# Start-up and first-slot order of the context, value and score work moved across four engines

A Trainium2 kernel in raw Bass, reviewed for correctness before it was run.

## The reference

~~~python
import numpy as np
import jax
import jax.numpy as jnp
def _softmax(x, axis=-1):
    return jax.nn.softmax(x, axis=axis)
def _gelu(x):
    return jax.nn.gelu(x, approximate=True)
def _silu(x):
    return jax.nn.silu(x)
def _sigmoid(x):
    return jax.nn.sigmoid(x)
def _layernorm(x, axis=-1, eps=1e-05):
    m = jnp.mean(x, axis=axis, keepdims=True)
    v = jnp.var(x, axis=axis, keepdims=True)
    return (x - m) / jnp.sqrt(v + eps)
def _scatter_add(tgt, idx, src, axis=0):
    return tgt.at[idx].add(src)
def _segment_sum(src, seg, n):
    return jax.ops.segment_sum(src, seg, n)
kernel_name = 'mk_xattn_seq_d1_seqx_r2_d48443'
def setup_inputs(seed: int=0):
    np.random.seed(seed)
    _w = jnp.asarray
    def _rec_inputs():
        import jax
        import jax.numpy as jnp
        _rk = jax.random.key(seed)
        x = -0.000125 + 0.9999 * jax.random.normal(jax.random.fold_in(_rk, 1), (16, 512, 512), jnp.float32)
        _lenS = 512 - jax.random.randint(jax.random.fold_in(_rk, 7), (16,), 0, max(1, 512 // 4) + 1, jnp.int32)
        _lenS2 = 120 - jax.random.randint(jax.random.fold_in(_rk, 8), (16,), 0, max(1, 120 // 4) + 1, jnp.int32)
        _ctx_512P = jax.random.normal(jax.random.fold_in(_rk, 11), (16, 16, 256), jnp.float32)
        _ctx_512c = jax.random.dirichlet(jax.random.fold_in(_rk, 511), 0.3 * jnp.ones((16,), jnp.float32), (16, 120))
        _ctx_512t = jnp.einsum('bsk,bkd->bsd', _ctx_512c, _ctx_512P)
        _ctx_512t = _ctx_512t * jax.lax.rsqrt(jnp.mean(jnp.square(_ctx_512t)) + 1e-12) * 0.953939
        ctx_512 = 0.000227908 + 0.99994 * (_ctx_512t + 0.3 * jax.random.normal(jax.random.fold_in(_rk, 611), (16, 120, 256), jnp.float32))
        return (x, ctx_512)
    x, ctx_512 = _rec_inputs()
    def _L0_xattn_setup():
        import jax, jax.numpy as jnp
        import numpy as np
        B, T, E = (8, 2048, 512)
        M, L = (128, 256)
        EPS = 1e-06
        key = jax.random.key(seed)
        ks = jax.random.split(key, 5)
        return {'emb': jax.random.normal(ks[0], (B, T, E), dtype=jnp.float32), 'latent': jax.random.normal(ks[1], (B, M, L), dtype=jnp.float32), 'Wq': jax.random.normal(ks[2], (E, E), dtype=jnp.float32) * (1.0 / np.sqrt(E)), 'bq': jnp.zeros((E,), dtype=jnp.float32), 'Wk': jax.random.normal(ks[3], (L, E), dtype=jnp.float32) * (1.0 / np.sqrt(L)), 'bk': jnp.zeros((E,), dtype=jnp.float32), 'Wv': jax.random.normal(ks[4], (L, E), dtype=jnp.float32) * (1.0 / np.sqrt(L)), 'bv': jnp.zeros((E,), dtype=jnp.float32), 'gamma': jnp.ones((E,), dtype=jnp.float32), 'beta': jnp.zeros((E,), dtype=jnp.float32)}
    _L0_xattn_all = _L0_xattn_setup()
    _L0_xattn_in = {k: v for k, v in _L0_xattn_all.items() if k in ('Wq', 'bq', 'Wk', 'bk', 'Wv', 'bv', 'gamma', 'beta')}
    del _L0_xattn_all
    return {'x': x, 'ctx_512': ctx_512, 'L0_xattn_Wq': _L0_xattn_in['Wq'], 'L0_xattn_bq': _L0_xattn_in['bq'], 'L0_xattn_Wk': _L0_xattn_in['Wk'], 'L0_xattn_bk': _L0_xattn_in['bk'], 'L0_xattn_Wv': _L0_xattn_in['Wv'], 'L0_xattn_bv': _L0_xattn_in['bv'], 'L0_xattn_gamma': _L0_xattn_in['gamma'], 'L0_xattn_beta': _L0_xattn_in['beta']}
def reference(x, ctx_512, L0_xattn_Wq, L0_xattn_bq, L0_xattn_Wk, L0_xattn_bk, L0_xattn_Wv, L0_xattn_bv, L0_xattn_gamma, L0_xattn_beta):
    import jax
    import jax.numpy as jnp
    def _L0_xattn_ref(emb, latent, Wq, bq, Wk, bk, Wv, bv, gamma, beta):
        import jax, jax.numpy as jnp
        import numpy as np
        B, T, E = (8, 2048, 512)
        M, L = (128, 256)
        EPS = 1e-06
        q = jnp.einsum('bte,ef->btf', emb, Wq) + bq
        k = jnp.einsum('bml,le->bme', latent, Wk) + bk
        v = jnp.einsum('bml,le->bme', latent, Wv) + bv
        scale = 1.0 / jnp.sqrt(jnp.asarray(E, dtype=q.dtype))
        w = jnp.einsum('bte,bme->btm', q, k) * scale
        w = jax.nn.softmax(w, axis=1)
        pred = jnp.einsum('btm,bme->bte', w, v)
        x = pred + emb
        mu = jnp.mean(x, axis=-1, keepdims=True)
        var = jnp.var(x, axis=-1, keepdims=True)
        return (x - mu) * jax.lax.rsqrt(var + EPS) * gamma + beta
    x = _L0_xattn_ref(x, ctx_512, L0_xattn_Wq, L0_xattn_bq, L0_xattn_Wk, L0_xattn_bk, L0_xattn_Wv, L0_xattn_bv, L0_xattn_gamma, L0_xattn_beta)
    return x
_drawn_inputs = setup_inputs
def setup_inputs(seed=0):
    import zlib
    import numpy as np
    out = dict(_drawn_inputs(seed))
    spreads = {'L0_xattn_bq': (0.0, 0.8),
     'L0_xattn_bk': (0.0, 0.572),
     'L0_xattn_bv': (0.0, 0.306),
     'L0_xattn_gamma': (1.0, 0.2),
     'L0_xattn_beta': (0.0, 0.1)}
    factors = {}
    for name, (base, spread) in spreads.items():
        noise = np.random.default_rng([zlib.crc32(name.encode()), seed]).standard_normal(out[name].shape)
        drawn = base * np.exp(spread * noise) if base else spread * noise
        out[name] = jnp.asarray(drawn.astype(out[name].dtype))
    for name, factor in factors.items():
        out[name] = (out[name] * factor).astype(out[name].dtype)
    return out
~~~

## The kernel before

This version passed the check below.

Parts that the change does not touch are left out, as marked.

~~~python
from contextlib import ExitStack
import concourse.bass as bass
from concourse import mybir
P = 128
F32 = mybir.dt.float32
F16 = mybir.dt.float16
I32 = mybir.dt.int32
ALU = mybir.AluOpType
ACT = mybir.ActivationFunctionType
AX = mybir.AxisListType
EPS = 1e-6
RING = 4
LOOP_FROM = 2
POOL_J = 3
LAST_POOL_J = (2, 2, 1)
SQUARE_J = 2
PROB_SCALE = 2.0 ** 15
HIGH, LOW = 0, 1
PASSES = ((HIGH, HIGH), (HIGH, LOW), (LOW, HIGH))
EXPONENT_MASK = 0x7F800000
SCALE_FIELD = 127 + 127 + 14
BACK_FIELD = 14
LEAST_BOUND = 2.0 ** -100
CTX_PARTS = 4
WK, WQ, WV = CTX_PARTS, CTX_PARTS + 1, CTX_PARTS + 2
def cross_attention(nc, x, ctx_in, Wq, bq, Wk, bk, Wv, bv, gamma, beta, out):
    B, T, E = x.shape
    _, M, L = ctx_in.shape
    RJ = T // P
    EC = E // P
    FC = Wq.shape[1] // P
    LC = L // P
    SCALE = float(E) ** -0.5
    assert T == RJ * P and E == EC * P and L == LC * P and M <= P and EC * M + 1 <= 512
    assert LC == 2 and FC == 4 and EC == 4 and B * L <= 2 * RJ * E
    with ExitStack() as stack:
        def sb(name, shape, dt=F32):
            return stack.enter_context(nc.sbuf_tensor(name, shape, dt))
        def bank(name, shape, dt=F32):
            return stack.enter_context(nc.psum_tensor(name, shape, dt))
        def sem(name):
            return stack.enter_context(nc.semaphore(name))
        ident = sb("ident", [P, P])
        wq_nat = sb("wq_nat", [P, EC, E])
        wk_nat = sb("wk_nat", [P, LC, E])
        wqT = sb("wqT", [P, FC, E])
        wkT = sb("wkT", [P, FC, L])
        wv = sb("wv", [P, LC, E])
        wv_part = sb("wv_part", [P, 2, LC, E], F16)
        qk_part = sb("qk_part", [P, 2, LC, E], F16)
        w_part = sb("w_part", [P, 2, LC], F16)
        bq_all = sb("bq_all", [P, E])
        bk_all = sb("bk_all", [P, E])
        bv_all = sb("bv_all", [P, E])
        gamma_all = sb("gamma_all", [P, E])
        beta_all = sb("beta_all", [P, E])
        junk = sb("junk", [P, EC + LC + 1, E])
        act_junk = sb("act_junk", [P, B * L + LC * E], F16)
        act_warm = sb("act_warm", [P, RJ])
        u_col = sb("u_col", [P, EC])
        w_col = sb("w_col", [P, LC])
        d_col = sb("d_col", [P, 1])
        own_bound = sb("own_bound", [P, 7])
# ... lines 64 to 75 left out
        ctx_nat = sb("ctx_nat", [M, RING, L])
        ctxT = sb("ctxT", [P, 2, 2, LC, M], F16)
        xbuf = sb("xbuf", [P, RING, RJ, E])
        obuf = sb("obuf", [P, 2, RJ, E])
        xT = sb("xT", [P, EC, T])
        gT = sb("gT", [P, 2, EC, M])
        c_key = sb("c_key", [M, 2, 1])
        probs = sb("probs", [M, T])
        prob_part = sb("prob_part", [M, 2, T], F16)
        v_scaled = sb("v_scaled", [M, 2, E])
        v_part = sb("v_part", [M, 2, 2, E], F16)
        s_max = sb("s_max", [M, 1])
        s_neg = sb("s_neg", [M, 1])
# ... lines 89 to 111 left out
        y_ps = (pv_ps[0], pv_ps[1], v_ps, pv_ps[0])
        ctxT_v = ctx_ps[:, 0:LC * M].rearrange("p (c m) -> p c m", m=M)
        g_v = g_ps[:, 0:EC * M].rearrange("p (c m) -> p c m", m=M)
        ckey_v = g_ps[0:M, EC * M:EC * M + 1]
        ctx_all = obuf[0:M].rearrange("m q j e -> m (q j e)")[:, 0:B * L]
        ident_set = sem("ident_set")
# ... lines 118 to 123 left out
        bv_in = sem("bv_in")
        norm_in = sem("norm_in")
        ctx_loaded = [sem(f"ctx_loaded{k}") for k in range(RING)]
        x_in = [sem(f"x_in{k}") for k in range(RING)]
# ... lines 128 to 144 left out
        ctx_high = sem("ctx_high")
        ctx_low = sem("ctx_low")
        v_done = sem("v_done")
        v_copied = sem("v_copied")
        g_done = sem("g_done")
        g_copied = sem("g_copied")
# ... lines 151 to 158 left out
        prob_low = sem("prob_low")
        v_high = sem("v_high")
        v_low = sem("v_low")
        pv_done = sem("pv_done")
        y_done = sem("y_done")
        stats_done = sem("stats_done")
# ... lines 165 to 188 left out
        def is_in(s, low, high):
            return low <= s < high if isinstance(s, int) else True
        def obuf_fills(k, r):
            return 16 * (r * (RING // 2) + (k - 2) // 2 + 1)
        def is_slot(s, which):
            return isinstance(s, int) and s == which
        def pool_share(s):
            return LAST_POOL_J[s - B + 1] if isinstance(s, int) and s >= B - 1 else POOL_J
        def moved(s):
            return sum(POOL_J - share for share in LAST_POOL_J[:s - B + 1]) if isinstance(s, int) and s >= B else 0
        block = stack.enter_context(nc.Block())
        @block.sync
        def _(sp):
            def load_x(b, k):
                sp.dma_start(xbuf[:, k], x[bass.ds(b, 1)].rearrange("o (p j) e -> p (o j) e", j=RJ))\
                    .then_inc(x_in[k], 16)
            def load_ctx(b, k):
                sp.dma_start(ctx_nat[:, k], ctx_in[bass.ds(b, 1)].rearrange("o m l -> m (o l)"))\
                    .then_inc(ctx_loaded[k], 16)
            sp.dma_start(wk_nat[:], Wk.rearrange("(c p) f -> p c f", p=P)).then_inc(wk_in, 16)
            sp.dma_start(wq_nat[:], Wq.rearrange("(c p) f -> p c f", p=P)).then_inc(wq_in, 16)
            all_v = ctx_all.rearrange("m (b l) -> m b l", l=L)
            for h in range(2):
                sp.dma_start(all_v[:, h * B // 2:(h + 1) * B // 2],
                             ctx_in[h * B // 2:(h + 1) * B // 2].rearrange("b m l -> m b l"))\
                    .then_inc(ctx_all_in[h], 16)
            load_ctx(0, 0)
            sp.dma_start(wv[:], Wv.rearrange("(c p) e -> p c e", p=P)).then_inc(wv_in, 16)
            load_ctx(1, 1)
            load_x(0, 0)
            sp.dma_start(bv_all[:], bv.partition_broadcast(P)).then_inc(bv_in, 16)
            def slot(s, k, r):
                if is_in(s, 2, B - 2):
                    sp.wait_ge(ctx_turned, s - 1)
                if is_in(s, 0, B - 2):
                    load_ctx(s + 2, (k + 2) % RING)
                if is_in(s, 3, B - 1):
                    sp.wait_ge(norm_done, POOL_J * (s - 2))
                    sp.wait_ge(dve_gamma, (RJ - POOL_J) * (s - 2))
                if is_in(s, 0, B - 1):
                    load_x(s + 1, (k + 1) % RING)
                if is_slot(s, 0):
                    sp.dma_start(gamma_all[:], gamma.partition_broadcast(P)).then_inc(norm_in, 16)
                    sp.dma_start(beta_all[:], beta.partition_broadcast(P)).then_inc(norm_in, 16)
                if is_in(s, 3, B + 2):
                    sp.wait_ge(pool_out, s - 2)
# ... lines 235 to 246 left out
        def _(pe):
# ... lines 248 to 253 left out
            for h, ps in enumerate((ctx_ps, v_ps)):
                for f in range(2 * h, 2 * h + 2):
                    for c in range(LC):
                        col = (f - 2 * h) * L + c * P
                        mm = pe.transpose(ps[:, col:col + P], wk_nat[:, c, f * P:(f + 1) * P], ident[:])
# ... lines 259 to 262 left out
            def turn_wq(f):
                if f >= 2:
                    pe.wait_ge(wT_copied, 2 + f - 1)
                for c in range(EC):
                    mm = pe.transpose(xT_ps[f % 2][:, c, :], wq_nat[:, c, f * P:(f + 1) * P], ident[:])
                mm.then_inc(wT_turned, 1)
            def multiply_qk(f):
                pe.wait_ge(wT_copied, 2 + f + 1)
                for c in range(LC):
                    mm = pe.matmul(qk_ps[c][:], wkT[:, f, c * P:(c + 1) * P], wqT[:, f, :],
                                   start=(f == 0), stop=(f == FC - 1))
                    if f == FC - 1:
                        mm.then_inc(qk_done, 1)
            def turn_ctx(b, k, r):
                if is_in(b, 1, B):
                    pe.wait_ge(ctx_low, b)
                pe.wait_ge(ctx_loaded[k], 16 * (r + 1))
                for c in range(LC):
                    mm = pe.transpose(ctxT_v[:, c, :], ctx_nat[:, k, c * P:(c + 1) * P], ident[0:M, 0:M])
                mm.then_inc(ctx_turned, 1)
            def context_v(b, k):
                pe.wait_ge(ctx_low, b + 1)
                if is_in(b, 1, B):
                    pe.wait_ge(v_copied, b)
                if is_in(b, 3, B):
                    pe.wait_ge(y_done, RJ * (b - 3) + 3)
                steps = [(c, *parts) for c in range(LC) for parts in PASSES]
                for n, (c, of_ctx, of_w) in enumerate(steps):
                    mm = pe.matmul(v_ps[0:M, :], ctxT[:, k % 2, of_ctx, c, :], wv_part[:, of_w, c, :],
                                   start=(n == 0), stop=(n == len(steps) - 1))
                mm.then_inc(v_done, 1)
            def context_g(b, k, half):
                if half == 0 and is_in(b, 1, B):
                    pe.wait_ge(g_copied, 5 * b)
                steps = [(c, *parts) for c in range(LC) for parts in PASSES]
                for e in range(half * EC // 2, (half + 1) * EC // 2):
                    for n, (c, of_w, of_ctx) in enumerate(steps):
                        pe.matmul(g_v[:, e, :], qk_part[:, of_w, c, e * P:(e + 1) * P],
# ... lines 301 to 306 left out
            def turn_x(s, k, e):
                if is_in(s, 1, B) or e >= 2:
                    pe.wait_ge(xT_copied, EC * s + e - 1)
                for j in range(RJ):
                    mm = pe.transpose(xT_ps[e % 2][:, j, :], xbuf[:, k, j, e * P:(e + 1) * P], ident[:])
                mm.then_inc(xT_turned, 1)
            def product(b, k, j):
                if j == 0 and is_in(b, 1, B):
                    pe.wait_ge(y_done, RJ * b)
                if j == 2 and is_in(b, 0, B - 2):
                    pe.wait_ge(v_copied, b + 3)
                if j == 3:
                    pe.wait_ge(y_done, RJ * b + 1)
                for n, (of_p, of_v) in enumerate(PASSES):
                    if j == 0 and n == len(PASSES) - 1:
                        pe.wait_ge(prob_low, b + 1)
                    mm = pe.matmul(y_ps[j][:], prob_part[:, of_p, j * P:(j + 1) * P], v_part[:, k % 2, of_v, :],
                                   start=(n == 0), stop=(n == len(PASSES) - 1))
                mm.then_inc(pv_done, 1)
            def scores(s, k):
                for e in range(EC):
                    pe.wait_ge(g_copied, 5 * s + e + 1)
                    pe.wait_ge(xT_copied, EC * s + e + 1)
                    mm = pe.matmul(s_ps[0:M, :], gT[:, k % 2, e, :], xT[:, e, :],
                                   start=(e == 0), stop=(e == EC - 1))
                mm.then_inc(scores_done, 1)
            turn_wq(0)
# ... lines 334 to 337 left out
            pe.wait_ge(wT_copied, 1)
            turn_ctx(0, 0, 0)
            turn_wq(3)
            multiply_qk(2)
            multiply_qk(3)
            keep_warm(14, pv_ps[0])
            pe.wait_ge(wT_copied, 2 + FC)
            pe.wait_ge(x_in[0], 16)
            turn_x(0, 0, 0)
            turn_x(0, 0, 1)
            pe.wait_ge(high_split, 2)
            pe.wait_ge(low_split, 2)
            pe.wait_ge(ctx_low, 1)
            context_g(0, 0, 0)
            context_g(0, 0, 1)
            turn_x(0, 0, 2)
            turn_x(0, 0, 3)
            turn_ctx(1, 1, 0)
            scores(0, 0)
            pe.wait_ge(high_split, 3)
            pe.wait_ge(low_split, 3)
            context_v(0, 0)
            pe.wait_ge(ctx_low, 2)
            context_g(1, 1, 0)
            context_g(1, 1, 1)
            context_v(1, 1)
            turn_ctx(2, 2, 0)
            def slot(s, k, r):
                if is_slot(s, 0):
                    return
                main, last = is_in(s, 0, B), is_in(s, 1, B + 1)
                more = is_in(s, 0, B - 1)
                k1 = (k + 1) % RING
                if main:
                    pe.wait_ge(x_in[k], 16 * (r + 1))
                    turn_x(s, k, 0)
                    turn_x(s, k, 1)
                if more:
                    context_v(s + 1, k1)
                if main:
                    turn_x(s, k, 2)
                    turn_x(s, k, 3)
                if more:
                    context_g(s + 1, k1, 0)
                    context_g(s + 1, k1, 1)
                if is_slot(s, B):
                    pe.wait_ge(y_done, RJ * (B - 1))
                    keep_warm(26, pv_ps[0])
                if last:
                    pe.wait_ge(v_low, s)
                    pe.wait_ge(prob_high, s)
                    product(s - 1, k + 1, 0)
                    product(s - 1, k + 1, 1)
                    product(s - 1, k + 1, 2)
                if is_in(s, 0, B - 2):
                    turn_ctx(s + 2, (k + 2) % RING, r + (k + 2) // RING)
                if last:
                    product(s - 1, k + 1, 3)
                if main:
                    scores(s, k)
            slots(pe, slot)
        @block.scalar
        def _(act):
            act.dma_start(bq_all[:], bq.partition_broadcast(P)).then_inc(bqk_in, 16)
            act.dma_start(bk_all[:], bk.partition_broadcast(P)).then_inc(bqk_in, 16)
            act.wait_ge(constants_set, 3)
            act.activation(act_warm[:], eps_all[:], ACT.Copy)
            act.wait_ge(wT_turned, 1)
            act.activation(wkT[:, 0:2, :], ctx_ps[:].rearrange("p (f l) -> p f l", l=L), ACT.Copy)\
                .then_inc(wT_copied, 1)
            act.wait_ge(wT_turned, 2)
            act.activation(wkT[:, 2:4, :], v_ps[:].rearrange("p (f l) -> p f l", l=L), ACT.Copy)\
                .then_inc(wT_copied, 1)
            act.wait_ge(bound_cleared, 1)
            act.activation(act_junk[:, B * L:B * L + LC * E].rearrange("p (c e) -> p c e", e=E), wk_nat[:], ACT.Abs,
                           accum_out=own_bound[:, WK:WK + 1]).then_inc(act_bounds, 1)
            part = B * L // CTX_PARTS
            def copy_wqT(f):
                act.wait_ge(wT_turned, 3 + f)
                act.activation(wqT[:, f, :].rearrange("p (c q) -> p c q", q=P), xT_ps[f % 2][:], ACT.Copy)\
                    .then_inc(wT_copied, 1)
            def sum_ctx(h):
# ... lines 420 to 429 left out
            act.wait_ge(scales_done, 1)
            def ctx_to_high(b, k):
                act.wait_ge(ctx_turned, b + 1)
                if is_in(b, 2, B):
                    act.wait_ge(g_done, b - 1)
                act.activation(ctxT[:, k % 2, HIGH], ctxT_v, ACT.Copy, scale=scale[:, 0:1]).then_inc(ctx_high, 1)
            def copy_xT(s, e):
                act.wait_ge(xT_turned, EC * s + e + 1)
                act.activation(xT[:, e, :].rearrange("p (j q) -> p j q", q=P), xT_ps[e % 2][:], ACT.Copy)\
                    .then_inc(xT_copied, 1)
            def copy_g(b, k):
                act.wait_ge(g_done, b + 1)
                for e in range(EC):
                    act.activation(gT[:, k % 2, e, :], g_v[:, e, :], ACT.Identity, scale=back_g[:],
                                   bias=u_col[:, e:e + 1]).then_inc(g_copied, 1)
                if is_in(b, 2, B):
                    act.wait_ge(bias_done, b - 1)
                act.activation(c_key[:, k % 2], ckey_v, ACT.Identity, scale=back_g[0:M, :], bias=d_col[0:M, :])\
                    .then_inc(g_copied, 1)
            ctx_to_high(0, 0)
            for c in range(LC):
                act.wait_ge(qk_done, c + 1)
                act.activation(qk_part[:, HIGH, c, :], (g_ps, s_ps)[c][:], ACT.Copy, scale=scale[:, 1:2])\
                    .then_inc(high_split, 1)
            copy_xT(0, 0)
            copy_xT(0, 1)
            act.wait_ge(back_done, 1)
            act.wait_ge(dots_done, LC + 1 + EC)
            copy_g(0, 0)
            copy_xT(0, 2)
            copy_xT(0, 3)
            act.wait_ge(scales_done, 2)
            act.activation(wv_part[:, HIGH], wv[:], ACT.Copy, scale=scale[:, 2:3]).then_inc(high_split, 1)
            ctx_to_high(1, 1)
            def slot(s, k, r):
                kb, kn = (k - 1) % RING, (k - 2) % RING
                main = is_in(s, 1, B)
                if is_in(s, 0, B):
                    act.wait_ge(v_copied, s + 1)
                    if is_in(s, 2, B):
                        act.wait_ge(pv_done, RJ * (s - 1))
                    act.activation(v_part[:, k % 2, HIGH], v_scaled[:, k % 2], ACT.Copy).then_inc(v_high, 1)
                if main:
                    copy_xT(s, 0)
                    copy_xT(s, 1)
                if is_in(s, 1, B + 1):
                    act.wait_ge(bias_done, s)
                    act.activation(probs[:], s_ps[0:M, :], ACT.Exp, bias=s_bias[:], scale=SCALE,
                                   accum_out=s_sum[:]).then_inc(probs_done, 1)
                    act.wait_ge(by_done, s)
                    act.activation(prob_part[:, HIGH], probs[:], ACT.Copy, scale=s_by[:]).then_inc(prob_high, 1)
                if main:
                    copy_xT(s, 2)
                    copy_xT(s, 3)
                if is_in(s, 2, B + 2):
                    act.wait_ge(shift_done, s - 1)
                    act.wait_ge(obuf_free[k % 2], obuf_fills(k, r))
                    for j in range(pool_share(s)):
                        act.activation(obuf[:, k % 2, j, :], xbuf[:, kn, j, :], ACT.Identity,
                                       bias=shift[:, j:j + 1], scale=rstd[:, j:j + 1]).then_inc(norm_done, 1)
                if is_in(s, 1, B - 2):
                    ctx_to_high(s + 2, k + 2)
                if is_in(s, 0, B - 1):
                    copy_g(s + 1, k + 1)
                if is_slot(s, 0):
                    ctx_to_high(s + 2, k + 2)
                if is_in(s, 1, B + 1):
                    act.wait_ge(sums_negated, s)
                    for j in range(RJ if is_slot(s, B) else SQUARE_J):
                        if is_slot(s, B) and j:
                            act.wait_ge(sums_negated, s + j)
                        act.activation(square_junk[:, j], xbuf[:, kb, j, :], ACT.Square, bias=neg_mean[:, j:j + 1],
                                       accum_out=square_sum[:, j:j + 1]).then_inc(squares_done, 1)
            slots(act, slot)
        @block.vector
        def _(dve):
            dve.memset(own_bound[:], 0.0).then_inc(bound_cleared, 1)
            dve.memset(minus_half[:], -0.5).then_inc(constants_set, 1)
            dve.memset(eps_all[:], EPS).then_inc(constants_set, 1)
            dve.memset(one_over_e[:], 1.0 / E).then_inc(constants_set, 1)
            def largest(out_, in_):
                dve.tensor_reduce(out_, in_, AX.X, ALU.max, apply_absolute_value=True).then_inc(dve_bounds, 1)
            def dot(n, in_, bias_row, out_):
                dve.scalar_tensor_tensor(junk[:, n], in_, 1.0, bias_row[:], ALU.mult, ALU.mult, accum_out=out_)\
                    .then_inc(dots_done, 1)
            dve.wait_ge(bqk_in, 2 * 16)
            largest(bq_bound[:], bq_all[:])
            dot(LC + EC, bk_all[:], bq_all, d_col[:])
            dve.wait_ge(wk_in, 16)
            for c in range(LC):
                dot(c, wk_nat[:, c], bq_all, w_col[:, c:c + 1])
            dve.wait_ge(wq_in, 16)
            dve.wait_ge(bound_cleared, 1)
            largest(own_bound[:, WQ:WQ + 1], wq_nat[:].rearrange("p c e -> p (c e)"))
            dot(LC, wq_nat[:, 0], bk_all, u_col[:, 0:1])
            dve.wait_ge(ctx_all_in[1], 16)
            dve.tensor_reduce(own_bound[0:M, CTX_PARTS - 1:CTX_PARTS], ctx_all[:, (CTX_PARTS - 1) * B * L // CTX_PARTS:],
                              AX.X, ALU.add, apply_absolute_value=True).then_inc(dve_bounds, 1)
            dve.wait_ge(wv_in, 16)
            step = 0
            def scales(instruction):
                nonlocal step
                step += 1
                instruction.then_inc(scales_step, 1)
                dve.wait_ge(scales_step, step)
            def exact_scales(low, high):
                scales(dve.tensor_scalar(bound[:, low:high], bound[:, low:high], LEAST_BOUND, None, ALU.max))
                scales(dve.tensor_scalar(field[:, low:high].bitcast(I32), bound[:, low:high].bitcast(I32),
                                         EXPONENT_MASK, None, ALU.bitwise_and))
                dve.tensor_scalar(scale[:, low:high].bitcast(I32), field[:, low:high].bitcast(I32), -1.0,
                                  float(SCALE_FIELD << 23), ALU.mult, ALU.add).then_inc(scales_done, 1)
                scales(dve.tensor_scalar(back[:, low:high].bitcast(I32), field[:, low:high].bitcast(I32),
                                         float(BACK_FIELD << 23), None, ALU.subtract))
            dve.wait_ge(dve_bounds, 3)
            dve.wait_ge(max_bounds, 1)
# ... lines 545 to 549 left out
            dve.wait_ge(scales_done, 1)
            dve.wait_ge(dots_done, LC + 1)
            scales(dve.tensor_scalar(w_part[:, HIGH], w_col[:], scale[:, 1:2], None, ALU.mult))
            dve.scalar_tensor_tensor(w_part[:, LOW], w_col[:], scale[:, 1:2], w_part[:, HIGH],
                                     ALU.mult, ALU.subtract)
            def low_part(out_, in_, by, high, n):
                dve.wait_ge(high_split, n)
                dve.scalar_tensor_tensor(out_, in_, by, high, ALU.mult, ALU.subtract).then_inc(low_split, 1)
            def ctx_to_low(b, k):
                dve.wait_ge(ctx_high, b + 1)
                dve.scalar_tensor_tensor(ctxT[:, k % 2, LOW], ctxT_v, scale[:, 0:1], ctxT[:, k % 2, HIGH],
                                         ALU.mult, ALU.subtract).then_inc(ctx_low, 1)
            ctx_to_low(0, 0)
            low_part(qk_part[:, LOW, 0, :], g_ps[:], scale[:, 1:2], qk_part[:, HIGH, 0, :], 1)
            low_part(qk_part[:, LOW, 1, :], s_ps[:], scale[:, 1:2], qk_part[:, HIGH, 1, :], 2)
            dve.wait_ge(wv_in, 16)
            largest(own_bound[:, WV:WV + 1], wv[:].rearrange("p c e -> p (c e)"))
            for c in range(1, EC):
                dot(LC + c, wq_nat[:, c], bk_all, u_col[:, c:c + 1])
            dve.wait_ge(max_bounds, 2)
            scales(dve.tensor_copy(bound[:, 2:3], max_bound[:, WV:WV + 1]))
            exact_scales(2, 3)
            dve.wait_ge(scales_done, 2)
            dve.tensor_tensor(back_v[:], back[:, 0:1], back[:, 2:3], ALU.mult).then_inc(back_done, 1)
            low_part(wv_part[:, LOW], wv[:], scale[:, 2:3], wv_part[:, HIGH], 3)
            dve.wait_ge(bv_in, 16)
            largest(bv_bound[:], bv_all[:])
            dve.wait_ge(back_done, 2)
            dve.wait_ge(dve_bounds, 5)
            scales(dve.scalar_tensor_tensor(bound[:, 3:4], bound[:, 0:1], bound[:, 2:3], bv_bound[:],
                                            ALU.mult, ALU.add))
            exact_scales(3, 4)
            dve.wait_ge(scales_done, 3)
            dve.tensor_tensor(onto_v[:], back_v[:], scale[:, 3:4], ALU.mult)
            dve.tensor_scalar(back_y[:], back[:, 3:4], 1.0 / PROB_SCALE, None, ALU.mult)
            scales(dve.tensor_scalar(bv_scaled[:], bv_all[:], scale[:, 3:4], None, ALU.mult))
            def copy_v(b, k):
                dve.wait_ge(v_done, b + 1)
                if is_in(b, 2, B):
                    dve.wait_ge(v_low, b - 1)
                dve.scalar_tensor_tensor(v_scaled[:, k % 2], v_ps[0:M, :], onto_v[0:M, :], bv_scaled[0:M, :],
                                         ALU.mult, ALU.add).then_inc(v_copied, 1)
            ctx_to_low(1, 1)
            copy_v(0, 0)
            def slot(s, k, r):
                kb, kn = (k - 1) % RING, (k - 2) % RING
                softmax, finish = is_in(s, 1, B + 1), is_in(s, 2, B + 2)
                groups = range(pool_share(s), RJ)
                def probs_to_low():
                    dve.wait_ge(prob_high, s)
                    dve.scalar_tensor_tensor(prob_part[:, LOW], probs[:], s_by[:], prob_part[:, HIGH],
                                             ALU.mult, ALU.subtract).then_inc(prob_low, 1)
                if softmax:
                    dve.wait_ge(g_copied, 5 * s)
                    dve.wait_ge(scores_done, s)
                    dve.tensor_reduce(s_max[:], s_ps[0:M, :], AX.X, ALU.max).then_inc(max_done, 1)
                    dve.wait_ge(max_done, s)
                    dve.tensor_scalar(s_neg[:], s_max[:], c_key[:, (k + 1) % 2], -SCALE, ALU.add, ALU.mult)\
                        .then_inc(neg_done, 1)
                    dve.wait_ge(neg_done, s)
                    dve.tensor_scalar(s_bias[:], c_key[:, (k + 1) % 2], SCALE, s_neg[:], ALU.mult, ALU.add)\
                        .then_inc(bias_done, 1)
                late = is_slot(s, B - 1) or is_slot(s, B)
                def center(j):
                    if is_slot(s, B + 1):
                        dve.wait_ge(sums_negated, B - 1 + RJ)
                    else:
                        dve.wait_ge(aggr_done, (RJ - SQUARE_J) * (s - 1))
                        dve.wait_ge(mean_negated, s - 1)
                    dve.wait_ge(obuf_free[k % 2], obuf_fills(k, r))
                    if j < RJ - 1 or is_slot(s, B + 1):
                        by, op = neg_mean[:, j:j + 1], ALU.add
                    else:
                        by, op = mean_var[:, j, 0:1], ALU.subtract
                    dve.scalar_tensor_tensor(obuf[:, k % 2, j, :], xbuf[:, kn, j, :], by, gamma_all[:], op, ALU.mult)\
                        .then_inc(dve_gamma, 1)
                def rescale(j):
                    dve.wait_ge(rstd_done, s if is_slot(s, B + 1) and j >= 2 else s - 1)
                    dve.wait_ge(dve_gamma, (RJ - POOL_J) * (s - 2) + moved(s) + j - groups[0] + 1)
                    done = dve.scalar_tensor_tensor(obuf[:, k % 2, j, :], obuf[:, k % 2, j, :],
                                                    rstd[:, j:j + 1], beta_all[:], ALU.mult, ALU.add)
                    if not is_in(s, 2, B + 1):
                        done.then_inc(tail_out[j], 1)
                    elif j == RJ - 1:
                        done.then_inc(dve_out, 1)
                if is_slot(s, 1):
                    copy_v(1, 1)
                    ctx_to_low(2, 2)
                    dve.wait_ge(norm_in, 2 * 16)
                if finish:
                    center(groups[0])
                    if not late:
                        for j in groups[1:]:
                            center(j)
                if softmax:
                    dve.wait_ge(probs_done, s)
                    dve.reciprocal(s_rec[:], s_sum[:]).then_inc(rec_done, 1)
                    dve.wait_ge(rec_done, s)
                    dve.tensor_scalar(s_by[:], s_rec[:], PROB_SCALE, None, ALU.mult).then_inc(by_done, 1)
                if finish:
                    if late:
                        for j in groups[1:]:
                            center(j)
                    if late:
                        probs_to_low()
                    for j in groups[0:1] if late else groups:
                        rescale(j)
                if softmax and not late:
                    probs_to_low()
                if is_in(s, 1, B - 1):
                    copy_v(s + 1, k + 1)
                def residual(j):
                    dve.wait_ge(pv_done, RJ * (s - 1) + j + 1)
                    dve.scalar_tensor_tensor(xbuf[:, kb, j, :], y_ps[j][:], back_y[:], xbuf[:, kb, j, :], ALU.mult,
                                             ALU.add, accum_out=y_sum[:, j:j + 1] if j < SQUARE_J or is_slot(s, B) else None)\
                        .then_inc(y_done, 1)
                def statistics(j):
                    dve.wait_ge(y_done, RJ * (s - 1) + j + 1)
                    dve.bn_stats(stats[:, j, :], xbuf[:, kb, j, :]).then_inc(stats_done, 1)
                if softmax:
                    if is_in(s, 2, B + 1):
                        dve.wait_ge(shift_done, s - 1)
                    residual(0)
                    residual(1)
                if is_in(s, 1, B - 2):
                    ctx_to_low(s + 2, k + 2)
                if is_slot(s, B):
                    for j in range(RJ):
                        if j >= 2:
                            residual(j)
                        for done in (j - 1,) if 0 < j < RJ - 1 else (j - 1, j) if j == RJ - 1 else ():
                            dve.wait_ge(y_done, RJ * (B - 1) + done + 1)
                            dve.tensor_scalar(neg_mean[:, done:done + 1], y_sum[:, done:done + 1], -1.0 / E, None,
                                              ALU.mult).then_inc(sums_negated, 1)
                    for j in groups[1:]:
                        rescale(j)
                elif softmax:
                    residual(2)
                    dve.wait_ge(y_done, RJ * (s - 1) + SQUARE_J)
# ... lines 689 to 705 left out
        def _(pool):
# ... lines 707 to 719 left out
            pool.wait_ge(constants_set, 3)
            pool.wait_ge(norm_in, 2 * 16)
            def slot(s, k, r):
                share = pool_share(s)
                if is_in(s, 0, B):
                    pool.wait_ge(v_high, s + 1)
                    pool.tensor_tensor(v_part[:, k % 2, LOW], v_scaled[:, k % 2], v_part[:, k % 2, HIGH],
                                       ALU.subtract).then_inc(v_low, 1)
                if is_in(s, 2, B + 2):
# ... lines 729 to 733 left out
                    if is_in(s, 2, B + 1):
                        pool.tensor_tensor(obuf[:, k % 2, 0:share, :], obuf[:, k % 2, 0:share, :],
                                           beta_all[:].unsqueeze(1).broadcast_to([P, share, E]), ALU.add)\
                            .then_inc(pool_out, 1)
                    else:
                        for j in range(share):
                            pool.tensor_tensor(obuf[:, k % 2, j, :], obuf[:, k % 2, j, :], beta_all[:], ALU.add)\
                                .then_inc(tail_out[j], 1)
                if is_slot(s, B):
                    for turn, j in enumerate((0, 2)):
                        two = slice(j, j + 2)
# ... lines 745 to 754 left out
                        if j == 0:
                            pool.wait_ge(rstd_done, B)
                            pool.tensor_tensor(shift[:, 0:1], neg_mean[:, 0:1], rstd[:, 0:1], ALU.mult)\
                                .then_inc(shift_done, 1)
                elif is_in(s, 1, B + 1):
                    pool.wait_ge(squares_done, SQUARE_J * s)
                    pool.tensor_tensor(square_mean[:, 0:SQUARE_J], square_sum[:, 0:SQUARE_J],
# ... lines 762 to 777 left out
INPUTS = ["x", "ctx_512", "L0_xattn_Wq", "L0_xattn_bq", "L0_xattn_Wk", "L0_xattn_bk", "L0_xattn_Wv",
          "L0_xattn_bv", "L0_xattn_gamma", "L0_xattn_beta"]
def kernel(**inputs):
# ... lines 781 to 785 left out
    for name in INPUTS:
        a = np.ascontiguousarray(inputs[name])
        arrays[f"in_{name}"] = a
        args.append(nc.dram_tensor(f"in_{name}", a.shape, mybir.dt.from_np(a.dtype), kind="ExternalInput").ap())
    out = nc.dram_tensor("out", arrays["in_x"].shape, F32, kind="ExternalOutput").ap()
# ... lines 791 to 794 left out
~~~

## The change

The change shortens the path to the first softmax. The batch 0 context is loaded earlier, and the key-side work for batches 0 and 1 (context split, `context_g`, and scores for batch 0 only) runs ahead of the value-side work, which needs the late Wv scales. The value work (`context_v`, `copy_v`, `v_to_high`) for batches 0 and 1 now stands in slot 1, apart from `context_v(0, 0)`, which stays in PE's start-up code. From slot 2 on, the steady schedule stays as it was.

~~~diff
--- before.py
+++ after.py
@@ -206,14 +206,14 @@
                 sp.dma_start(ctx_nat[:, k], ctx_in[bass.ds(b, 1)].rearrange("o m l -> m (o l)"))\
                     .then_inc(ctx_loaded[k], 16)
             sp.dma_start(wk_nat[:], Wk.rearrange("(c p) f -> p c f", p=P)).then_inc(wk_in, 16)
             sp.dma_start(wq_nat[:], Wq.rearrange("(c p) f -> p c f", p=P)).then_inc(wq_in, 16)
+            load_ctx(0, 0)
             all_v = ctx_all.rearrange("m (b l) -> m b l", l=L)
             for h in range(2):
                 sp.dma_start(all_v[:, h * B // 2:(h + 1) * B // 2],
                              ctx_in[h * B // 2:(h + 1) * B // 2].rearrange("b m l -> m b l"))\
                     .then_inc(ctx_all_in[h], 16)
-            load_ctx(0, 0)
             sp.dma_start(wv[:], Wv.rearrange("(c p) e -> p c e", p=P)).then_inc(wv_in, 16)
             load_ctx(1, 1)
             load_x(0, 0)
             sp.dma_start(bv_all[:], bv.partition_broadcast(P)).then_inc(bv_in, 16)
@@ -353,16 +353,15 @@
             turn_x(0, 0, 2)
             turn_x(0, 0, 3)
             turn_ctx(1, 1, 0)
             scores(0, 0)
+            pe.wait_ge(ctx_low, 2)
+            context_g(1, 1, 0)
+            context_g(1, 1, 1)
+            turn_ctx(2, 2, 0)
             pe.wait_ge(high_split, 3)
             pe.wait_ge(low_split, 3)
             context_v(0, 0)
-            pe.wait_ge(ctx_low, 2)
-            context_g(1, 1, 0)
-            context_g(1, 1, 1)
-            context_v(1, 1)
-            turn_ctx(2, 2, 0)
             def slot(s, k, r):
                 if is_slot(s, 0):
                     return
                 main, last = is_in(s, 0, B), is_in(s, 1, B + 1)
@@ -371,13 +370,17 @@
                 if main:
                     pe.wait_ge(x_in[k], 16 * (r + 1))
                     turn_x(s, k, 0)
                     turn_x(s, k, 1)
-                if more:
+                if is_slot(s, 1):
+                    context_v(1, 1)
+                elif more:
                     context_v(s + 1, k1)
                 if main:
                     turn_x(s, k, 2)
                     turn_x(s, k, 3)
+                if is_slot(s, 1):
+                    context_v(2, 2)
                 if more:
                     context_g(s + 1, k1, 0)
                     context_g(s + 1, k1, 1)
                 if is_slot(s, B):
@@ -457,31 +460,41 @@
             act.wait_ge(dots_done, LC + 1 + EC)
             copy_g(0, 0)
             copy_xT(0, 2)
             copy_xT(0, 3)
+            ctx_to_high(1, 1)
             act.wait_ge(scales_done, 2)
             act.activation(wv_part[:, HIGH], wv[:], ACT.Copy, scale=scale[:, 2:3]).then_inc(high_split, 1)
-            ctx_to_high(1, 1)
             def slot(s, k, r):
                 kb, kn = (k - 1) % RING, (k - 2) % RING
                 main = is_in(s, 1, B)
-                if is_in(s, 0, B):
-                    act.wait_ge(v_copied, s + 1)
-                    if is_in(s, 2, B):
-                        act.wait_ge(pv_done, RJ * (s - 1))
-                    act.activation(v_part[:, k % 2, HIGH], v_scaled[:, k % 2], ACT.Copy).then_inc(v_high, 1)
-                if main:
+                def v_to_high(b):
+                    act.wait_ge(v_copied, b + 1)
+                    if is_in(b, 2, B):
+                        act.wait_ge(pv_done, RJ * (b - 1))
+                    act.activation(v_part[:, b % 2 if isinstance(b, int) else k % 2, HIGH],
+                                   v_scaled[:, b % 2 if isinstance(b, int) else k % 2], ACT.Copy).then_inc(v_high, 1)
+                if is_in(s, 2, B):
+                    v_to_high(s)
+                if main and not is_slot(s, 1):
                     copy_xT(s, 0)
                     copy_xT(s, 1)
                 if is_in(s, 1, B + 1):
                     act.wait_ge(bias_done, s)
                     act.activation(probs[:], s_ps[0:M, :], ACT.Exp, bias=s_bias[:], scale=SCALE,
                                    accum_out=s_sum[:]).then_inc(probs_done, 1)
                     act.wait_ge(by_done, s)
                     act.activation(prob_part[:, HIGH], probs[:], ACT.Copy, scale=s_by[:]).then_inc(prob_high, 1)
+                if is_slot(s, 1):
+                    ctx_to_high(2, 2)
+                    v_to_high(0)
+                    copy_xT(1, 0)
+                    copy_xT(1, 1)
                 if main:
                     copy_xT(s, 2)
                     copy_xT(s, 3)
+                if is_slot(s, 1):
+                    v_to_high(1)
                 if is_in(s, 2, B + 2):
                     act.wait_ge(shift_done, s - 1)
                     act.wait_ge(obuf_free[k % 2], obuf_fills(k, r))
                     for j in range(pool_share(s)):
@@ -490,10 +503,8 @@
                 if is_in(s, 1, B - 2):
                     ctx_to_high(s + 2, k + 2)
                 if is_in(s, 0, B - 1):
                     copy_g(s + 1, k + 1)
-                if is_slot(s, 0):
-                    ctx_to_high(s + 2, k + 2)
                 if is_in(s, 1, B + 1):
                     act.wait_ge(sums_negated, s)
                     for j in range(RJ if is_slot(s, B) else SQUARE_J):
                         if is_slot(s, B) and j:
@@ -525,8 +536,9 @@
             dve.wait_ge(ctx_all_in[1], 16)
             dve.tensor_reduce(own_bound[0:M, CTX_PARTS - 1:CTX_PARTS], ctx_all[:, (CTX_PARTS - 1) * B * L // CTX_PARTS:],
                               AX.X, ALU.add, apply_absolute_value=True).then_inc(dve_bounds, 1)
             dve.wait_ge(wv_in, 16)
+            dot(LC + 1, wq_nat[:, 1], bk_all, u_col[:, 1:2])
             step = 0
             def scales(instruction):
                 nonlocal step
                 step += 1
@@ -561,17 +573,18 @@
                                          ALU.mult, ALU.subtract).then_inc(ctx_low, 1)
             ctx_to_low(0, 0)
             low_part(qk_part[:, LOW, 0, :], g_ps[:], scale[:, 1:2], qk_part[:, HIGH, 0, :], 1)
             low_part(qk_part[:, LOW, 1, :], s_ps[:], scale[:, 1:2], qk_part[:, HIGH, 1, :], 2)
+            for c in range(2, EC):
+                dot(LC + c, wq_nat[:, c], bk_all, u_col[:, c:c + 1])
             dve.wait_ge(wv_in, 16)
             largest(own_bound[:, WV:WV + 1], wv[:].rearrange("p c e -> p (c e)"))
-            for c in range(1, EC):
-                dot(LC + c, wq_nat[:, c], bk_all, u_col[:, c:c + 1])
             dve.wait_ge(max_bounds, 2)
             scales(dve.tensor_copy(bound[:, 2:3], max_bound[:, WV:WV + 1]))
             exact_scales(2, 3)
             dve.wait_ge(scales_done, 2)
             dve.tensor_tensor(back_v[:], back[:, 0:1], back[:, 2:3], ALU.mult).then_inc(back_done, 1)
+            ctx_to_low(1, 1)
             low_part(wv_part[:, LOW], wv[:], scale[:, 2:3], wv_part[:, HIGH], 3)
             dve.wait_ge(bv_in, 16)
             largest(bv_bound[:], bv_all[:])
             dve.wait_ge(back_done, 2)
@@ -588,10 +601,8 @@
                 if is_in(b, 2, B):
                     dve.wait_ge(v_low, b - 1)
                 dve.scalar_tensor_tensor(v_scaled[:, k % 2], v_ps[0:M, :], onto_v[0:M, :], bv_scaled[0:M, :],
                                          ALU.mult, ALU.add).then_inc(v_copied, 1)
-            ctx_to_low(1, 1)
-            copy_v(0, 0)
             def slot(s, k, r):
                 kb, kn = (k - 1) % RING, (k - 2) % RING
                 softmax, finish = is_in(s, 1, B + 1), is_in(s, 2, B + 2)
                 groups = range(pool_share(s), RJ)
@@ -631,12 +642,8 @@
                     if not is_in(s, 2, B + 1):
                         done.then_inc(tail_out[j], 1)
                     elif j == RJ - 1:
                         done.then_inc(dve_out, 1)
-                if is_slot(s, 1):
-                    copy_v(1, 1)
-                    ctx_to_low(2, 2)
-                    dve.wait_ge(norm_in, 2 * 16)
                 if finish:
                     center(groups[0])
                     if not late:
                         for j in groups[1:]:
@@ -645,8 +652,11 @@
                     dve.wait_ge(probs_done, s)
                     dve.reciprocal(s_rec[:], s_sum[:]).then_inc(rec_done, 1)
                     dve.wait_ge(rec_done, s)
                     dve.tensor_scalar(s_by[:], s_rec[:], PROB_SCALE, None, ALU.mult).then_inc(by_done, 1)
+                if is_slot(s, 1):
+                    ctx_to_low(2, 2)
+                    copy_v(0, 0)
                 if finish:
                     if late:
                         for j in groups[1:]:
                             center(j)
@@ -655,8 +665,11 @@
                     for j in groups[0:1] if late else groups:
                         rescale(j)
                 if softmax and not late:
                     probs_to_low()
+                if is_slot(s, 1):
+                    copy_v(1, 1)
+                    dve.wait_ge(norm_in, 2 * 16)
                 if is_in(s, 1, B - 1):
                     copy_v(s + 1, k + 1)
                 def residual(j):
                     dve.wait_ge(pv_done, RJ * (s - 1) + j + 1)
~~~

## The check

The check is the build for the chip, then a run in the instruction-level simulator with its race detector on. The run must end, and the outputs must be finite and agree with the reference within bounds. The ways it can end:

A. it passes
B. a data race: two accesses to the same memory (SBUF, PSUM or DRAM) that nothing orders, a PSUM bank conflict among them
C. a semaphore race: a wait that different increments can meet, or an increment or clear that is not ordered with a wait and can change what the wait sees
D. deadlock or hang: instructions wait on each other for ever, whether the build finds the cycle, the simulator stops, or the run times out
E. NaN or inf turns up in an output or on the way
F. wrong values: finite, but they differ from the reference by more than the check allows
G. a read of memory that was never written or still holds another tile's data, or an access out of bounds
H. the build refuses the kernel: no space, an operand or instruction that the hardware rules do not allow, or a check of the builder such as low-precision accumulation
I. the chip stops the program with an error

## The review, before the run

B = 16, RJ = EC = 4 and LC = 2. `ctxT`, `v_scaled`, `v_part`, `gT` and `c_key` have two halves indexed by `k % 2`. Only the start-up and slots 0 and 1 change order.

**`ctxT`, half 0: least trust.**
- Batches 0 and 2 share this half. Its readers for batch 0 on PE are `context_g(0, 0, *)` and `context_v(0, 0)`.
- Its next writers are `ctx_to_high(2, 2)` on ACT and `ctx_to_low(2, 2)` on DVE.
- `ctx_to_high` waits `ctx_turned >= 3` and, from `act.wait_ge(g_done, b - 1)`, `g_done >= 1`.
- `g_done` 1 marks `context_g(0)`, which precedes `context_v(0)` on PE in both versions. It never covered that read.
- Before, `turn_ctx(2, 2, 0)` followed `context_v(0, 0)` and `context_v(1, 1)` on PE, so `ctx_turned` 3 implied the read was over.
- Now PE runs `context_g(1, 1, *)`, `turn_ctx(2, 2, 0)`, the waits for split 3, then `context_v(0, 0)`. `ctx_turned` 3 fires before the read starts.

Other paths into ACT's write:
- `copy_g(1, 1)` needs `g_done` 2, which is earlier on PE than `context_v(0)`.
- Exp needs `bias_done` 1, which comes from `scores_done` 1 and `g_copied` 5. Both are earlier.
- `by_done` 1 needs only `probs_done` 1.
- DVE's first wait on `v_done` is in `copy_v(0, 0)`, placed after `by_done` and after `ctx_to_low(2, 2)`.
- ACT's `v_to_high(0)`, which inherits `v_done` through `v_copied` 1, comes after `ctx_to_high(2, 2)`.

So nothing orders PE's read of `ctxT[:, 0, HIGH]` before ACT's write. DVE's write of `ctxT[:, 0, LOW]` waits only for `ctx_high` 3 and has the same gap.

In time the matmuls probably finish first. ACT must still wait for DVE's bv scales, the max and exp, so values would likely be right. A detector that follows semaphores should still report the pair.

**`ctxT`, half 1.** `ctx_to_high(3, 3)` waits `ctx_turned` 4. That transpose follows `context_v(1, 1)` on PE, so it is safe. From batch 4 on, `context_v(b)` precedes `context_g(b)` on PE, so the `g_done` wait covers both reads.

**Deadlock.**
- DVE's early `ctx_to_low(1, 1)` needs ACT's `ctx_to_high(1, 1)`. That needs `copy_g(0, 0)` (`back_done` 1, `dots_done` 7), and DVE issues all of those increments earlier.
- `low_part(..., 3)` needs `high_split` 3, which ACT issues after `scales_done` 2.
- In slot 1, `context_v(1, 1)` needs `v_copied` 1 and `context_v(2, 2)` needs `ctx_low` 3 and `v_copied` 2. `copy_v(2)` needs `v_low` 1, and `product(0, ., 2)` needs `v_copied` 3. DVE, ACT and GpSimd provide each without waiting on a later PE step. No cycle found.

**Counts.** `dots_done` still reaches 7, with 3 reached before `w_part`. `v_copied`, `v_high`, `ctx_high` and `ctx_low` each still get one increment per batch, in batch order, from one engine.

**PSUM.**
- `v_ps`: each `context_v` waits for the previous copy, and `product` j = 2 waits `v_copied` 3.
- `ctx_ps`: `turn_ctx(2)` waits `ctx_low` 2.
- `g_ps`: `context_g(1)` and `context_g(2)` wait `g_copied` 5 and 10.
- `s_ps`: PE passes `prob_high` 1 before `scores(1, 1)`.

**Other buffers.**
- `xT` is rewritten only after `xT_turned` 5, behind `scores(0)` on PE.
- `v_scaled` half 0 is guarded by `v_low` 1.
- `v_part` half 0 is guarded by `pv_done` 4.
- `norm_in` is still awaited before gamma's first use in slot 2.
- Each `dot` has its own `junk` row.

**Indices.** `v_to_high` uses `b % 2` for static slots and `k % 2` in the loop, and each gives the half of its batch. Shapes, dtypes and numerics are unchanged.

Chances: A 10%, B 84%, C 2%, D 2%, E 0.3%, F 0.8%, G 0.5%, H 0.3%, I 0.1%.
Forecast: B.

## The result

The version failed with a data race.

~~~text
RaceCondition: Single-core race (core 0)
WRITE(ctxT) without proper synchronization with prior op READ(ctxT) which is PE instruction #158, but this WRITE is only synchronized with PE instructions through #156.
Prior Instruction I-427 :  PE Matmult out=[dt.float32@v_ps_set:[[512, 120], [1, 512]]] in=[dt.float16@wv_part_set+1024:[[2048, 128], [1, 512]], dt.float16@ctxT_set:[[960, 128], [1, 120]]] start_tensor_calc=False stop_tensor_calc=False tile_size=(128, 128) tile_position=(0, 0) 
Current Instruction I-1294 : ACT Activation wait:S[g_done]>=1 out=[dt.float16@ctxT_set:[[960, 128], [1, 240]]] in=[dt.float32@ctx_ps_set:[[512, 128], [1, 240]], 0, dt.float32@scale_set:[[4, 128], [1, 1]], 0] func=ActivationFunctionType.Copy  update:S[ctx_high]++1
~~~

## The repair

A later version passed the same check. Against the failing version:

~~~diff
--- before.py
+++ after.py
@@ -351,22 +351,22 @@
             context_g(0, 0, 0)
             context_g(0, 0, 1)
             turn_x(0, 0, 2)
             turn_x(0, 0, 3)
             turn_ctx(1, 1, 0)
             scores(0, 0)
             pe.wait_ge(ctx_low, 2)
             context_g(1, 1, 0)
             context_g(1, 1, 1)
-            turn_ctx(2, 2, 0)
             pe.wait_ge(high_split, 3)
             pe.wait_ge(low_split, 3)
             context_v(0, 0)
+            turn_ctx(2, 2, 0)
             def slot(s, k, r):
                 if is_slot(s, 0):
                     return
                 main, last = is_in(s, 0, B), is_in(s, 1, B + 1)
                 more = is_in(s, 0, B - 1)
                 k1 = (k + 1) % RING
                 if main:
                     pe.wait_ge(x_in[k], 16 * (r + 1))
                     turn_x(s, k, 0)
~~~

## Which parts matter

Each of these was run through the same check:

- only the part of the repair at lines 360 to 360 (from `turn_ctx(2, 2, 0)`) of the failing version: deadlocked ("DeadlockException: Deadlock detected! / simulate(): machine quiescent with 43 timeline(s) still parked — deadlock: /   core 0 I-1289: parked on SemWait { wait: SyncWait { sync_type: semaphore, id: 135, ant_name: Some("ctx_turned"), wait_mode: sem_ge_imm, wait_value: Some(3), wait_reg: None }, receive_overhead_ns: 4 }")
- only the part of the repair at lines 364 to 364 (from `def slot(s, k, r):`) of the failing version: failed with a data race ("PsumBankConflict: PSUM bank conflict (core 0): Activation READ(ctx_ps) and the earlier PE WRITE(ctx_ps) both use PSUM bank 2, partitions 0-31, and nothing orders them: the earlier instruction is PE instruction #164 and engine Activation is only synchronized with PE instructions through #156. Two engines may not access one 2048-byte PSUM bank within the same 32-partition quadrant at the same time, reads included and whether or not their bytes overlap (here partitions 0-127 on PE and 0-127 on Activation): the bank is one single-ported RAM per partition and")

## Why

**The fault.** `ctxT` has two halves indexed by `k % 2`, so batches 0 and 2 share half 0. `context_v(0, 0)` on PE reads that half, and `ctx_to_high(2, 2)` on ACT is the next to write it.

`ctx_to_high(2, 2)` has two waits that concern PE:
- `act.wait_ge(ctx_turned, b + 1)` asks for `ctx_turned` 3, which comes from `turn_ctx(2, 2, 0)`.
- `act.wait_ge(g_done, b - 1)` asks for `g_done` 1, which comes from `context_g(0)`.

`context_g(0)` stood before `context_v(0, 0)` on PE in both versions, so `g_done` 1 never covered the read by `context_v`. The passing version was covered three times: by `ctx_turned` 3, because `turn_ctx(2, 2, 0)` followed `context_v(0, 0)`, by `g_done` 2, because `context_g(1, 1, *)` followed `context_v(0, 0)` and ACT's slot 0 waited for it in `copy_g(1, 1)` before `ctx_to_high(2, 2)`, and by `v_copied` 1, because ACT's slot 0 waited for it, and so for `v_done` 1, before `ctx_to_high(2, 2)`. The change took away all three.

The change put `turn_ctx(2, 2, 0)` ahead of the waits for split 3 and of `context_v(0, 0)`. `ctx_turned` 3 then fires before the read. ACT's other waits up to that point lead to PE steps that are earlier still. `v_to_high(0)`, whose wait for `v_copied` 1 would imply `v_done` 1, now comes after the write.

**The message.** The reading matmul takes `wv_part_set+1024` and `ctxT_set` at offset 0, with `start_tensor_calc=False`. With 1024 elements in each of the two parts of `wv_part`, that is step n = 1 of `context_v(0, 0)`: c = 0, high context, low weight.

PE is known to ACT only through #156. The numbers fit #156 as the last transpose of `turn_ctx(2, 2, 0)` and #157 to #162 as the six matmuls. The run with a second `turn_ctx(2, 2, 0)` after them reports a transpose write at #164, which is 156 + 6 + 2.

DVE's `ctx_to_low(2, 2)` waits only for `ctx_high` 3, so its write to the low part has the same gap by the code. The printed report names only ACT's write.

**The repair.** It moves one line, `turn_ctx(2, 2, 0)`, back behind `context_v(0, 0)`. `ctx_turned` 3 then follows all six reads in PE's program order. ACT's write waits for it, and DVE's write follows through `ctx_high` 3. This is a real ordering, not a silenced report. The rest of the rescheduling stays and passes.

**The two halves apart.**
- Removal only deadlocks. In code order, ACT's slot 1 has `ctx_to_high(2, 2)` before `v_to_high(0)`. DVE's slot 1 has `ctx_to_low(2, 2)` before `copy_v(0, 0)`. PE's slot 1 has `context_v(1, 1)` before its next `turn_ctx`. ACT waits for `ctx_turned` 3, DVE for `ctx_high` 3, and PE, in `context_v(1, 1)`, for `v_copied` 1 from DVE. This agrees with the parked wait on `ctx_turned` 3.
- Insertion only leaves the early transpose, so `ctx_turned` 3 still fires at #156. The repeated transpose then writes `ctx_ps` with nothing ordering it against ACT's read, which is the bank conflict reported.

Both halves are therefore needed, and the repair has no idle line.

**Not settled.** The runs do not show whether any value was actually overwritten early. They also do not show why the tool names #158 rather than #157.

## On a chip

It could do harm: if ACT overtook PE, `context_v(0, 0)` would read batch 2's context as batch 0's and give silently wrong values, since the Trainium skill's page "Trainium Architecture — The Big Picture" says the engines run in parallel and synchronize only through semaphores. In the code ACT must first pass the bv scales, the maximum and the exp, so PE may be done in time, but that is only a matter of timing and no chip run is shown.

## The review in hindsight

The review was right in letter, buffer and pair of instructions. The deciding step was to ask what each semaphore of `ctx_to_high(2, 2)` proves in the new order: "`ctx_turned` 3 fires before the read starts." It had already noted that `g_done` 1 "never covered that read", so the lost order could not be made up there.

It then closed the indirect paths through `copy_g`, `bias_done`, `by_done` and `v_copied` one by one. That turned a suspicion into a finding. The tool's write, with `wait:S[g_done]>=1`, and its read in `context_v(0, 0)` are the pair it named.

Its remark that the matmuls "probably finish first" was put as an estimate without times, and no run tests it. It does not bear on the letter.

## What to carry to other kernels

When an instruction is moved earlier on one engine, list every buffer whose reuse leaned on its semaphore, not only the data it produces. Here `ctx_turned` announced a transpose and, by its place in PE's order, also released a half of `ctxT`. Do the same for a wait that is moved later: ACT's wait for `v_copied` 1 used to stand before the write and gave the same order. For a double-buffered tile with two readers, check that the writer's waits cover every reader, on each engine that reads, in the start-up code as well as in the steady loop.
